# A change to a kernel

A Trainium2 kernel in raw Bass. Each change is traced through the code before it is run; then its result is given, and at the end why.

## The inputs

From the reference program:

~~~python
kernel_name = 'mk_cond_resid_d1_seqx_r2_bba3f0'
_drawn_inputs = setup_inputs
def setup_inputs(seed: int=0):
    np.random.seed(seed)
    _w = jnp.asarray
    def _rec_inputs():
        import jax
        import jax.numpy as jnp
        _rk = jax.random.key(seed)
        x = -0.000125 + 0.9999 * jax.random.normal(jax.random.fold_in(_rk, 1), (16, 512, 512), jnp.float32)
        _lenS = 512 - jax.random.randint(jax.random.fold_in(_rk, 7), (16,), 0, max(1, 512 // 4) + 1, jnp.int32)
        _lenS2 = 512 - jax.random.randint(jax.random.fold_in(_rk, 8), (16,), 0, max(1, 512 // 4) + 1, jnp.int32)
        cond_1024 = -0.00493535 + 1.00056 * jax.random.normal(jax.random.fold_in(_rk, 11), (16, 512), jnp.float32)
        return (x, cond_1024)
    x, cond_1024 = _rec_inputs()
    def _L0_cond_setup():
        import jax, jax.numpy as jnp
        import numpy as np
        import math
        N, T, D, H = (64, 256, 512, 512)
        key = jax.random.key(seed)
        k1, k2, k3, k4 = jax.random.split(key, 4)
        x = jax.random.normal(k1, (N, T, D), dtype=jnp.float32)
        h0 = jax.random.normal(k2, (N, H), dtype=jnp.float32)
        Wx = jax.random.normal(k3, (D, 4 * H), dtype=jnp.float32) / math.sqrt(D)
        Wh = jax.random.normal(k4, (H, 4 * H), dtype=jnp.float32) / math.sqrt(H)
        b = jnp.zeros((4 * H,), dtype=jnp.float32)
        return {'x': x, 'h0': h0, 'Wx': Wx, 'Wh': Wh, 'b': b}
    _L0_cond_all = _L0_cond_setup()
    _L0_cond_in = {k: v for k, v in _L0_cond_all.items() if k in ('Wx', 'Wh', 'b')}
    del _L0_cond_all
    return {'x': x, 'cond_1024': cond_1024, 'L0_cond_Wx': _L0_cond_in['Wx'], 'L0_cond_Wh': _L0_cond_in['Wh'], 'L0_cond_b': _L0_cond_in['b']}
def setup_inputs(seed=0):
    import zlib
    import numpy as np
    out = dict(_drawn_inputs(seed))
    spreads = {'L0_cond_b': (0.0, 0.1)}
    factors = {}
    for name, (base, spread) in spreads.items():
        noise = np.random.default_rng([zlib.crc32(name.encode()), seed]).standard_normal(out[name].shape)
        drawn = base * np.exp(spread * noise) if base else spread * noise
        out[name] = jnp.asarray(drawn.astype(out[name].dtype))
    for name, factor in factors.items():
        out[name] = (out[name] * factor).astype(out[name].dtype)
    return out
~~~

## The kernel

This version passes the check below.

~~~python
from contextlib import ExitStack
import concourse.bass as bass
from concourse import mybir
ALU = mybir.AluOpType
ACT = mybir.ActivationFunctionType
AX = mybir.AxisListType
F32 = mybir.dt.float32
F16 = mybir.dt.float16
BF16 = mybir.dt.bfloat16
I32 = mybir.dt.int32
TINY = 2.0 ** -60
G, Q, C, B = 4, 4, 4, 16
NG = 2
CHUNK = 16
QUARTER = 4
QUARTERS = CHUNK // QUARTER
GATE_ORDER = (3, 1, 0, 2)
def lstm_kernel(nc, x, h0, wx, wh, bias, out):
    P, T = out.shape[0], out.shape[1]
    F = C * B
    CHUNKS = T // CHUNK
    HALF = CHUNK // 2
    GL = 256
    assert P == 128 and T % CHUNK == 0 and CHUNKS >= 2 and x.shape[1] == T // 2
    with ExitStack() as ctx:
        def sb(name, shape, dt):
            return ctx.enter_context(nc.sbuf_tensor(name, shape, dt))
        def psum(name, shape, dt):
            return ctx.enter_context(nc.psum_tensor(name, shape, dt))
        def sem(name):
            return ctx.enter_context(nc.semaphore(name))
        w32 = {k: sb(f"{k}32", [128, C, NG * Q, GL], F32) for k in ("wx", "wh")}
        w_high = {k: sb(f"{k}_high", [128, C, NG * Q, GL], F16) for k in ("wx", "wh")}
        w_low = {k: sb(f"{k}_low", [128, C, NG * Q, GL], F16) for k in ("wx", "wh")}
        b_rows = sb("b_rows", [128, NG, GL], F32)
        h0_feat = sb("h0_feat", [128, C, B], F32)
        ones = sb("ones", [128, 128], F32)
        ones_16 = sb("ones_16", [128, 128], BF16)
        w_tops = sb("w_tops", [128, 2, C], F32)
        tops = sb("tops", [128, 3], F32)
        bounds = sb("bounds", [128, 3], F32)
        exponents = sb("exponents", [128, 3], I32)
        scale_bits = sb("scale_bits", [128, 3], I32)
        inverse_bits = sb("inverse_bits", [128, 3], I32)
        wx_scale, wh_scale, h0_scale = (scale_bits[:, n:n + 1].bitcast(F32) for n in range(3))
        wx_inverse, wh_inverse = (inverse_bits[:, n:n + 1].bitcast(F32) for n in range(2))
        half_scale = sb("half_scale", [128, 2], F32)
        top_scale = sb("top_scale", [128, 1], F32)
        h0_cap = sb("h0_cap", [128, 1], F32)
        factors = sb("factors", [128, 4], F32)
        x_tops = sb("x_tops", [128, 4], F32)
        x_top = sb("x_top", [128, 1], BF16)
        x_bound = sb("x_bound", [128, 1], F32)
        x_exponent = sb("x_exponent", [128, 1], I32)
        x_scale_bits = sb("x_scale_bits", [128, 1], I32)
        acc_scale = sb("acc_scale", [128, 1], F32)
        scales = [sb(f"scales{i}", [128, 4], F32) for i in range(2)]
        inverses = [sb(f"inverses{i}", [128, 4], I32) for i in range(2)]
        x_ring = [sb(f"x_ring{i}", [128, CHUNK // 2, 2 * F], F32) for i in range(2)]
        x_halves = sb("x_halves", [128, CHUNK // 2, C, 2, 2 * B], F16)
        step_mask = sb("step_mask", [128, 2], F32)
        out_ring = [sb(f"out_ring{i}", [128, HALF, F], F32) for i in range(2)]
        h_halves = [sb(f"h_halves{i}", [128, C, 3, B], F16) for i in range(2)]
        h_feat = [sb(f"h_feat{i}", [128, C, B], F32) for i in range(2)]
        turned = [sb(f"turned{n}", [128, 8, 2, B], F32) for n in range(NG)]
        o_preact = [sb(f"o_preact{n}", [128, 2, B], F32) for n in range(NG)]
        gates = [[sb(f"gates{p}{n}", [128, 5, 2 * B], F32) for n in range(NG)] for p in range(2)]
        products = [sb(f"products{n}", [128, 2, 2 * B], F32) for n in range(NG)]
        o_gate = [sb(f"o_gate{n}", [128, 2 * B], F32) for n in range(NG)]
        acc = [psum(f"acc{p}", [128, NG, 512], F32) for p in range(2)]
        x_acc = [psum(f"x_acc{i}", [128, NG, GL], F32) for i in range(2)]
        wx_sums = acc[1][:, 1, 0:4]
        wh_sums = acc[0][:, 1, 0:4]
        mailbox = [psum(f"mailbox{n}", [128, 512], F32) for n in range(NG)]
        preact = [mailbox[n][:, 0:96].rearrange("p (k b) -> p k b", b=B) for n in range(NG)]
        cell = [mailbox[n][:, 128:128 + 2 * B] for n in range(NG)]
        x_sums = mailbox[1][:, 256:257]
        cell_tanh = [mailbox[n][:, 480:480 + 2 * B] for n in range(NG)]
        w_loaded = {k: [sem(f"{k}_loaded{c}") for c in range(C)] for k in ("wx", "wh")}
        b_loaded = sem("b_loaded")
        h0_loaded = sem("h0_loaded")
        x_loaded = [sem(f"x_loaded{i}") for i in range(2)]
        out_free = [sem(f"out_free{i}") for i in range(2)]
        ones_ready = sem("ones_ready")
        zeroed = sem("zeroed")
        dve_setup = sem("dve_setup")
        tops_ready = sem("tops_ready")
        sums_ready = sem("sums_ready")
        wx_scale_ready = sem("wx_scale_ready")
        wh_scale_ready = sem("wh_scale_ready")
        wx_high_done = sem("wx_high_done")
        wh_high_done = sem("wh_high_done")
        wx_low_done = sem("wx_low_done")
        wh_low_done = sem("wh_low_done")
        b_ready = sem("b_ready")
        x_tops_done = sem("x_tops_done")
        x_top_ready = sem("x_top_ready")
        x_sum_ready = sem("x_sum_ready")
        x_scale_ready = sem("x_scale_ready")
        scale_step = sem("scale_step")
        x_high_ready = sem("x_high_ready")
        x_ready = sem("x_ready")
        acc_opened = sem("acc_opened")
        bias_placed = sem("bias_placed")
        x_summed = sem("x_summed")
        acc_filled = sem("acc_filled")
        mask_cleared = sem("mask_cleared")
        mask_ready = sem("mask_ready")
        acc_ready = sem("acc_ready")
        turned_ready = sem("turned_ready")
        preact_ready = sem("preact_ready")
        gates_ready = sem("gates_ready")
        o_preact_ready = [sem(f"o_preact_ready{n}") for n in range(NG)]
        o_ready = sem("o_ready")
        products_ready = sem("products_ready")
        cell_ready = sem("cell_ready")
        cell_kept = sem("cell_kept")
        h_parts_ready = [sem(f"h_parts_ready{n}") for n in range(NG)]
        h_high_ready = sem("h_high_ready")
        h_feat_ready = sem("h_feat_ready")
        h_ready = sem("h_ready")
        out_ready = sem("out_ready")
        block = ctx.enter_context(nc.Block())
        @block.sync
        def _(sp):
            for c in range(C):
                sp.dma_start(w32["wx"][:, c, 0:Q], wx[:, c, 0:Q]).then_inc(w_loaded["wx"][c], 16)
            sp.dma_start(x_ring[0][:], x[:, 0:CHUNK // 2, :]).then_inc(x_loaded[0], 16)
            for c in range(C):
                sp.dma_start(w32["wh"][:, c, 0:Q], wh[:, c, 0:Q]).then_inc(w_loaded["wh"][c], 16)
            sp.dma_start(x_ring[1][:], x[:, CHUNK // 2:CHUNK, :]).then_inc(x_loaded[1], 16)
            for first in range(0, T, QUARTER):
                chunk, at = divmod(first, CHUNK)
                half, slot = divmod(at, HALF)
                sp.wait_ge(out_ready, first + QUARTER)
                sp.dma_start(out[:, first:first + QUARTER, :], out_ring[half][:, slot:slot + QUARTER]).then_inc(out_free[half], 16)
                if chunk + 2 < CHUNKS:
                    ahead = first // 2 + CHUNK
                    sp.dma_start(x_ring[chunk % 2][:, at // 2:at // 2 + QUARTER // 2], x[:, ahead:ahead + QUARTER // 2, :])\
                        .then_inc(x_loaded[chunk % 2], 16)
            for half in range(2):
                sp.wait_ge(out_free[half], 32 * CHUNKS + 1)
        @block.gpsimd
        def _(pool):
            pool.memset(ones[:], 1.0).then_inc(ones_ready, 1)
            pool.memset(ones_16[:], 1.0).then_inc(ones_ready, 1)
            for p in range(2):
                pool.memset(h_halves[p][:], 0.0).then_inc(zeroed, 1)
                for n in range(NG):
                    pool.memset(gates[p][n][:], 0.0).then_inc(zeroed, 1)
            for half in range(2):
                pool.memset(out_ring[half][:], 0.0).then_inc(out_free[half], 1)
            for parity in range(2):
                pool.memset(step_mask[:, parity:parity + 1], parity).then_inc(mask_cleared, 1)
            pool.wait_ge(mask_cleared, 2)
            for j in range(Q):
                for parity in range(2):
                    pool.memset(step_mask[32 * j:32 * j + B, parity:parity + 1], 1 - parity).then_inc(mask_ready, 1)
            pool.wait_ge(mask_ready, 2 * Q)
            for half in range(2):
                pool.wait_ge(out_free[half], 1)
            for t in range(T):
                pool.wait_ge(turned_ready, NG * t + 1)
                pool.tensor_tensor(o_preact[0][:], turned[0][:, 6:8, 0, :], turned[0][:, 6:8, 1, :], ALU.add)\
                    .then_inc(o_preact_ready[0], 1)
                par = t % 2
                following = (t + 1) // CHUNK % 2
                if t + 1 < T and (t + 1) % CHUNK == 0 or t == 0:
                    pool.wait_ge(x_scale_ready, (t + 1) // CHUNK + 1)
                for n in range(NG):
                    pool.wait_ge(o_ready, NG * t + n + 1)
                    pool.tensor_scalar(o_gate[n][:], gates[par][n][:, 4, :], 1.0, scales[following][:, 1:2], ALU.add, ALU.mult)\
                        .then_inc(h_parts_ready[n], 1)
        @block.scalar
        def _(act):
            for c in range(C):
                act.dma_start(w32["wx"][:, c, Q:], wx[:, c, Q:]).then_inc(w_loaded["wx"][c], 16)
            act.dma_start(h0_feat[:], h0).then_inc(h0_loaded, 16)
            for c in range(C):
                act.dma_start(w32["wh"][:, c, Q:], wh[:, c, Q:]).then_inc(w_loaded["wh"][c], 16)
            act.dma_start(b_rows[:], bias).then_inc(b_loaded, 16)
            def high_of_w(k, n, c, done):
                act.activation(w_high[k][:, c, :, 0:64], w32[k][:, c, :, 0:64], ACT.Copy, scale=scale_bits[:, n:n + 1].bitcast(F32))
                act.activation(w_high[k][:, c, :, 64:GL], w32[k][:, c, :, 64:GL], ACT.Copy, scale=half_scale[:, n:n + 1])\
                    .then_inc(done, 1)
            act.wait_ge(wx_scale_ready, 1)
            for c in range(C):
                high_of_w("wx", 0, c, wx_high_done)
            def high_of_x(chunk, q):
                two = slice(QUARTER // 2 * q, QUARTER // 2 * (q + 1))
                act.activation(x_halves[:, two, :, 0, :], x_ring[chunk % 2][:, two, :].rearrange("p t (c b) -> p t c b", b=2 * B),
                               ACT.Copy, scale=scales[chunk % 2][:, 0:1]).then_inc(x_high_ready, 1)
            rescale = [act.alloc_register(f"rescale{p}") for p in range(2)]
            b_scale = [act.alloc_register(f"b_scale{p}") for p in range(2)]
            act.wait_ge(wh_scale_ready, 1)
            high_of_w("wh", 1, 0, wh_high_done)
            act.wait_ge(x_loaded[0], 16)
            act.wait_ge(x_scale_ready, 1)
            high_of_x(0, 0)
            high_of_w("wh", 1, 1, wh_high_done)
            high_of_x(0, 1)
            high_of_w("wh", 1, 2, wh_high_done)
            high_of_w("wh", 1, 3, wh_high_done)
            act.reg_load(rescale[0], inverses[0][0:1, 3:4])
            act.reg_load(b_scale[0], scales[0][0:1, 3:4].bitcast(I32))
            def place_bias(pair):
                act.activation(x_acc[pair % 2][:], b_rows[:], ACT.Copy, scale=b_scale[2 * pair // CHUNK % 2]).then_inc(bias_placed, 1)
            def fill(t):
                act.activation(acc[t % 2][:, :, 0:GL], x_acc[t // 2 % 2][:], ACT.Copy, scale=step_mask[:, t % 2:t % 2 + 1])\
                    .then_inc(acc_filled, 1)
            act.wait_ge(b_ready, 1)
            act.wait_ge(acc_opened, 2 * NG + 2)
            place_bias(0)
            place_bias(1)
            act.wait_ge(mask_ready, 2 * Q)
            act.wait_ge(x_summed, 1)
            fill(0)
            for t in range(T):
                par = t % 2
                chunk, at = divmod(t, CHUNK)
                if t % 2 == 1 and t + 3 < T:
                    act.wait_ge(acc_filled, t + 1)
                    place_bias((t + 3) // 2)
                if t + 1 < T:
                    if t % 2 == 1:
                        act.wait_ge(x_summed, (t + 1) // 2 + 1)
                    fill(t + 1)
                def three_gates(n):
                    act.wait_ge(preact_ready, NG * t + n + 1)
                    act.activation(gates[par][n][:, 1:4, :], preact[n].rearrange("p (g c) b -> p g (c b)", c=2), ACT.Tanh,
                                   scale=rescale[chunk % 2]).then_inc(gates_ready, 1)
                def last_gate(n):
                    act.wait_ge(o_preact_ready[n], t + 1)
                    act.activation(gates[par][n][:, 4, :], o_preact[n][:].rearrange("p c b -> p (c b)"), ACT.Tanh,
                                   scale=rescale[chunk % 2]).then_inc(o_ready, 1)
                def tanh_of_cell(n):
                    act.wait_ge(cell_ready, NG * t + n + 1)
                    act.activation(cell_tanh[n], cell[n], ACT.Tanh, scale=0.5)\
                        .then_inc(h_parts_ready[n], 1)
                three_gates(0)
                last_gate(0)
                three_gates(1)
                tanh_of_cell(0)
                last_gate(1)
                tanh_of_cell(1)
                if chunk == 0 and at in (0, 1):
                    high_of_x(chunk, at + 2)
                if at in (11, 12, 13, 14) and chunk + 1 < CHUNKS:
                    if at == 11:
                        act.wait_ge(x_scale_ready, chunk + 2)
                        act.reg_load(rescale[(chunk + 1) % 2], inverses[(chunk + 1) % 2][0:1, 3:4])
                        act.reg_load(b_scale[(chunk + 1) % 2], scales[(chunk + 1) % 2][0:1, 3:4].bitcast(I32))
                        act.wait_ge(x_loaded[(chunk + 1) % 2], 16 + 16 * QUARTERS * ((chunk + 1) // 2))
                    high_of_x(chunk + 1, at - 11)
        @block.tensor
        def _(pe):
            pe.wait_ge(ones_ready, 2)
            pe.wait_ge(tops_ready, 1)
            pe.matmul(wx_sums[:, 0:1], ones[:], tops[:, 0:1], start=True, stop=True).then_inc(sums_ready, 1)
            pe.wait_ge(x_top_ready, 1)
            pe.matmul(x_sums, ones_16[:], x_top[:], start=True, stop=True).then_inc(x_sum_ready, 1)
            pe.wait_ge(tops_ready, 2)
            pe.matmul(wh_sums[:, 1:3], ones[:], tops[:, 1:3], start=True, stop=True).then_inc(sums_ready, 1)
            def input_part(pair, of):
                for c in of:
                    for half, w in ((0, w_high["wx"]), (1, w_high["wx"]), (0, w_low["wx"])):
                        for j in range(Q):
                            last = pe.matmul(x_acc[pair % 2][32 * j:32 * j + 32], x_halves[:, pair % (CHUNK // 2), c, half],
                                             w[:, c].rearrange("p (n q) g -> p q n g", q=Q)[:, j],
                                             start=False, stop=False, skip_group_check=True)
                return last
            def recurrent_low(par, n, of):
                for c in of:
                    for j in range(Q):
                        pe.matmul(acc[par][32 * j:32 * j + 32, n, 0:GL], h_halves[1 - par][:, c, 0:2], w_low["wh"][:, c, n * Q + j],
                                  start=False, stop=False, skip_group_check=True)
            def recurrent_high(par, n, of):
                for c in of:
                    for j in range(Q):
                        last = pe.matmul(acc[par][32 * j:32 * j + 32, n, 0:GL], h_halves[1 - par][:, c, 1:3], w_high["wh"][:, c, n * Q + j],
                                         start=False, stop=c == C - 1, skip_group_check=True)
                return last
            pe.wait_ge(wx_low_done, C)
            pe.wait_ge(zeroed, 6)
            for p in range(2):
                for n in range(NG):
                    for j in range(Q):
                        opened = pe.matmul(acc[p][32 * j:32 * j + 32, n, 0:GL], h_halves[0][:, 0, 0:2], w_high["wx"][:, 0, j],
                                           start=True, stop=False, skip_group_check=True)
                    opened.then_inc(acc_opened, 1)
            for i in range(2):
                for j in range(Q):
                    opened = pe.matmul(x_acc[i][32 * j:32 * j + 32], h_halves[0][:, 0, 0:2],
                                       w_high["wx"][:, 0].rearrange("p (n q) g -> p q n g", q=Q)[:, j],
                                       start=True, stop=False, skip_group_check=True)
                opened.then_inc(acc_opened, 1)
            pe.wait_ge(x_ready, 1)
            pe.wait_ge(bias_placed, 1)
            input_part(0, (0, 1, 2, 3)).then_inc(x_summed, 1)
            pe.wait_ge(bias_placed, 2)
            input_part(1, (0, 1))
            pe.wait_ge(acc_filled, 1)
            pe.wait_ge(h_ready, NG)
            for c in range(C):
                pe.wait_ge(wh_low_done, c + 1)
                recurrent_low(0, 0, (c,))
                first = recurrent_high(0, 0, (c,))
                recurrent_low(0, 1, (c,))
                second = recurrent_high(0, 1, (c,))
                if c == C - 1:
                    first.then_inc(acc_ready, 1)
                    second.then_inc(acc_ready, 1)
            for t in range(T):
                par = t % 2
                chunk, at = divmod(t, CHUNK)
                if t > 0:
                    pe.wait_ge(h_high_ready, NG * t + 1)
                    recurrent_low(par, 0, (0, 1))
                    recurrent_low(par, 1, (0, 1))
                    pe.wait_ge(h_ready, NG * t + 1)
                    recurrent_high(par, 0, (0, 1))
                    pe.wait_ge(h_high_ready, NG * t + 2)
                    recurrent_low(par, 0, (2, 3))
                    pe.wait_ge(h_ready, NG * t + 2)
                    recurrent_high(par, 0, (2, 3)).then_inc(acc_ready, 1)
                    recurrent_high(par, 1, (0, 1))
                    recurrent_low(par, 1, (2, 3))
                    recurrent_high(par, 1, (2, 3)).then_inc(acc_ready, 1)
                if at == 6 and chunk + 1 < CHUNKS:
                    pe.wait_ge(x_top_ready, chunk + 2)
                    pe.matmul(x_sums, ones_16[:], x_top[:], start=True, stop=True).then_inc(x_sum_ready, 1)
                if t + 1 < T:
                    pair = (t + 3) // 2
                    if 2 * pair >= T:
                        pe.wait_ge(acc_filled, t + 2)
                    elif t % 2 == 1:
                        if at == 13:
                            pe.wait_ge(x_ready, QUARTERS * (chunk + 1) + 1)
                        pe.wait_ge(bias_placed, pair + 1)
                        input_part(pair, (0,))
                        pe.wait_ge(acc_filled, t + 2)
                        input_part(pair, (1,))
                    else:
                        input_part(pair, (2,))
                        pe.wait_ge(acc_filled, t + 2)
                        input_part(pair, (3,)).then_inc(x_summed, 1)
        @block.vector
        def _(dve):
            count = [0]
            def then(ins):
                count[0] += 1
                ins.then_inc(dve_setup, 1)
                dve.wait_ge(dve_setup, count[0])
            def search_w(k, n, c):
                dve.wait_ge(w_loaded[k][c], 32)
                dve.tensor_reduce(w_tops[:, n, c:c + 1], w32[k][:, c], AX.XY, ALU.max, apply_absolute_value=True)\
                    .then_inc(dve_setup, 1)
                count[0] += 1
            def scale_of(sums, a, b):
                then(dve.tensor_scalar(bounds[:, a:b], sums[:, a:b], TINY, None, ALU.max))
                then(dve.tensor_scalar(exponents[:, a:b], bounds[:, a:b].bitcast(I32), 0x7F800000, None, ALU.bitwise_and))
                dve.tensor_scalar(scale_bits[:, a:b], exponents[:, a:b], -1.0, float((127 + 14 + 127) << 23), ALU.mult, ALU.add)
                then(dve.tensor_scalar(inverse_bits[:, a:b], exponents[:, a:b], float(-(14 << 23)), None, ALU.add))
            def low_of_w(k, n, c, high_done, done):
                dve.wait_ge(high_done, c + 1)
                dve.scalar_tensor_tensor(w_low[k][:, c, :, 0:64], w32[k][:, c, :, 0:64], scale_bits[:, n:n + 1].bitcast(F32),
                                         w_high[k][:, c, :, 0:64], ALU.mult, ALU.subtract)
                dve.scalar_tensor_tensor(w_low[k][:, c, :, 64:GL], w32[k][:, c, :, 64:GL], half_scale[:, n:n + 1],
                                         w_high[k][:, c, :, 64:GL], ALU.mult, ALU.subtract).then_inc(done, 1)
            for c in range(C):
                search_w("wx", 0, c)
            dve.wait_ge(dve_setup, count[0])
            dve.tensor_reduce(tops[:, 0:1], w_tops[:, 0], AX.X, ALU.max).then_inc(tops_ready, 1)
            dve.wait_ge(x_loaded[0], 16)
            dve.tensor_reduce(x_top[:], x_ring[0][:], AX.XY, ALU.max, apply_absolute_value=True).then_inc(x_top_ready, 1)
            dve.wait_ge(sums_ready, 1)
            scale_of(wx_sums, 0, 1)
            dve.tensor_scalar(half_scale[:, 0:1], wx_scale, 0.5, None, ALU.mult).then_inc(wx_scale_ready, 1)
            dve.wait_ge(h0_loaded, 16)
            then(dve.tensor_reduce(tops[:, 2:3], h0_feat[:], AX.XY, ALU.max, apply_absolute_value=True))
            dve.wait_ge(wx_scale_ready, 1)
            for c in range(C):
                search_w("wh", 1, c)
            dve.wait_ge(dve_setup, count[0])
            dve.tensor_reduce(tops[:, 1:2], w_tops[:, 1], AX.X, ALU.max).then_inc(tops_ready, 1)
            def x_bound_of():
                dve.tensor_scalar(x_bound[:], x_sums, TINY, None, ALU.max).then_inc(scale_step, 1)
            def x_exponent_of():
                dve.tensor_scalar(x_exponent[:], x_bound[:].bitcast(I32), 0x7F800000, None, ALU.bitwise_and).then_inc(scale_step, 1)
            def x_scale_of():
                dve.tensor_scalar(x_scale_bits[:], x_exponent[:], -1.0, float((127 + 14 + 127) << 23), ALU.mult, ALU.add)\
                    .then_inc(scale_step, 1)
            def acc_scale_of():
                dve.tensor_scalar(acc_scale[:], x_scale_bits[:].bitcast(F32), wx_scale, top_scale[:], ALU.mult, ALU.min)\
                    .then_inc(scale_step, 1)
            def scales_of(par):
                dve.tensor_scalar(scales[par][:], factors[:], acc_scale[:], None, ALU.mult).then_inc(scale_step, 1)
            def inverses_of(par):
                dve.tensor_scalar(inverses[par][:], scales[par][:].bitcast(I32), -1.0, float(254 << 23), ALU.mult, ALU.add)\
                    .then_inc(x_scale_ready, 1)
            dve.wait_ge(x_sum_ready, 1)
            x_bound_of()
            dve.wait_ge(scale_step, 1)
            x_exponent_of()
            dve.wait_ge(scale_step, 2)
            x_scale_of()
            low_of_w("wx", 0, 0, wx_high_done, wx_low_done)
            dve.wait_ge(sums_ready, 2)
            scale_of(wh_sums, 1, 3)
            dve.tensor_scalar(half_scale[:, 1:2], wh_scale, 0.5, None, ALU.mult).then_inc(wh_scale_ready, 1)
            low_of_w("wx", 0, 1, wx_high_done, wx_low_done)
            dve.tensor_scalar(top_scale[:], wh_scale, 2.0 ** 13, None, ALU.mult)
            dve.tensor_scalar(h0_cap[:], wh_scale, h0_scale, None, ALU.mult)
            dve.tensor_copy(factors[:, 0:1], wx_inverse)
            dve.tensor_scalar(factors[:, 1:2], wh_inverse, 0.5, None, ALU.mult)
            dve.tensor_copy(factors[:, 2:3], wh_inverse)
            then(dve.memset(factors[:, 3:4], 1.0))
            dve.wait_ge(scale_step, 3)
            acc_scale_of()
            dve.wait_ge(scale_step, 4)
            then(dve.tensor_scalar(acc_scale[:], acc_scale[:], h0_cap[:], None, ALU.min))
            scales_of(0)
            dve.wait_ge(scale_step, 5)
            inverses_of(0)
            low_of_w("wx", 0, 2, wx_high_done, wx_low_done)
            low_of_w("wx", 0, 3, wx_high_done, wx_low_done)
            dve.wait_ge(zeroed, 6)
            dve.wait_ge(x_scale_ready, 1)
            dve.tensor_scalar(h_halves[1][:, :, 1, :], h0_feat[:], scales[0][:, 2:3], None, ALU.mult).then_inc(h_high_ready, NG)
            dve.wait_ge(h_high_ready, NG)
            dve.scalar_tensor_tensor(h_halves[1][:, :, 2, :], h0_feat[:], scales[0][:, 2:3], h_halves[1][:, :, 1, :],
                                     ALU.mult, ALU.subtract).then_inc(h_ready, NG)
            dve.wait_ge(b_loaded, 16)
            dve.tensor_scalar(b_rows[:, :, 64:GL], b_rows[:, :, 64:GL], 0.5, None, ALU.mult).then_inc(b_ready, 1)
            def low_of_x(chunk, q):
                two = slice(QUARTER // 2 * q, QUARTER // 2 * (q + 1))
                halves = x_halves[:, two].rearrange("p t c s b -> p (t c) s b")
                dve.wait_ge(x_high_ready, QUARTERS * chunk + q + 1)
                dve.scalar_tensor_tensor(halves[:, :, 1, :], x_ring[chunk % 2][:, two, :].rearrange("p t (c b) -> p (t c) b", b=2 * B),
                                         scales[chunk % 2][:, 0:1], halves[:, :, 0, :], ALU.mult, ALU.subtract).then_inc(x_ready, 1)
            low_of_x(0, 0)
            for c in range(C):
                low_of_w("wh", 1, c, wh_high_done, wh_low_done)
            low_of_x(0, 1)
            for t in range(T):
                par = t % 2
                chunk, at = divmod(t, CHUNK)
                later = (chunk + 1) % 2
                following = (t + 1) // CHUNK % 2
                nth = [NG * t + n + 1 for n in range(NG)]
                def turn(n):
                    dve.wait_ge(acc_ready, nth[n])
                    dve.transpose(turned[n][:].rearrange("p g s b -> p (g s b)"), acc[par][:, n, 0:GL]).then_inc(turned_ready, 1)
                def add_three(n):
                    dve.wait_ge(turned_ready, nth[n])
                    dve.tensor_tensor(preact[n], turned[n][:, 0:6, 0, :], turned[n][:, 0:6, 1, :], ALU.add)\
                        .then_inc(preact_ready, 1)
                def add_last(n):
                    dve.tensor_tensor(o_preact[n][:], turned[n][:, 6:8, 0, :], turned[n][:, 6:8, 1, :], ALU.add)\
                        .then_inc(o_preact_ready[n], 1)
                def gate_products(n):
                    dve.wait_ge(gates_ready, nth[n])
                    dve.scalar_tensor_tensor(products[n][:], gates[par][n][:, 2:4, :], 1.0, gates[par][n][:, 0:2, :],
                                             ALU.add, ALU.mult).then_inc(products_ready, 1)
                def new_cell(n):
                    dve.wait_ge(products_ready, nth[n])
                    dve.scalar_tensor_tensor(cell[n], products[n][:, 0, :], 0.5, products[n][:, 1, :],
                                             ALU.mult, ALU.add).then_inc(cell_ready, 1)
                def keep_cell(n):
                    dve.scalar_tensor_tensor(gates[1 - par][n][:, 0, :], products[n][:, 0, :], 0.5, products[n][:, 1, :],
                                             ALU.mult, ALU.add).then_inc(cell_kept, 1)
                def high_of_h(n):
                    og, ct = (k.rearrange("p (c b) -> p c b", b=B) for k in (o_gate[n][:], cell_tanh[n]))
                    dve.wait_ge(h_parts_ready[n], 2 * (t + 1))
                    dve.tensor_tensor(h_halves[par][:, 2 * n:2 * n + 2, 1, :], og, ct, ALU.mult).then_inc(h_high_ready, 1)
                def full_h(n):
                    og, ct = (k.rearrange("p (c b) -> p c b", b=B) for k in (o_gate[n][:], cell_tanh[n]))
                    dve.tensor_tensor(h_feat[par][:, 2 * n:2 * n + 2, :], og, ct, ALU.mult).then_inc(h_feat_ready, 1)
                def low_of_h(n):
                    cs = slice(2 * n, 2 * n + 2)
                    dve.wait_ge(h_feat_ready, nth[n])
                    dve.tensor_tensor(h_halves[par][:, cs, 2, :], h_feat[par][:, cs, :], h_halves[par][:, cs, 1, :], ALU.subtract)\
                        .then_inc(h_ready, 1)
                turn(0)
                add_three(0)
                turn(1)
                gate_products(0)
                if at == 6 and chunk + 1 < CHUNKS:
                    dve.wait_ge(x_sum_ready, chunk + 2)
                add_three(1)
                new_cell(0)
                add_last(1)
                gate_products(1)
                high_of_h(0)
                new_cell(1)
                full_h(0)
                keep_cell(0)
                low_of_h(0)
                high_of_h(1)
                full_h(1)
                keep_cell(1)
                low_of_h(1)
                dve.wait_ge(cell_kept, NG * (t + 1))
                half, slot = divmod(at, HALF)
                if slot == 0:
                    dve.wait_ge(out_free[half], 32 * chunk + 1)
                x_now = x_ring[chunk % 2][:, at // 2, :].rearrange("p (c s b) -> p c s b", s=2, b=B)[:, :, at % 2, :]
                dve.scalar_tensor_tensor(out_ring[half][:, slot, :].rearrange("p (c b) -> p c b", b=B), h_feat[par][:],
                                         inverses[following][:, 2:3].bitcast(F32), x_now, ALU.mult, ALU.add).then_inc(out_ready, 1)
                if chunk == 0 and at in (1, 2):
                    low_of_x(chunk, at + 1)
                if chunk + 1 == CHUNKS:
                    continue
                if at in (1, 2, 3, 4):
                    if at == 1:
                        dve.wait_ge(x_loaded[later], 16 + 16 * QUARTERS * ((chunk + 1) // 2))
                    q = at - 1
                    dve.tensor_reduce(x_tops[:, q:q + 1], x_ring[later][:, QUARTER // 2 * q:QUARTER // 2 * (q + 1), :], AX.XY, ALU.max,
                                      apply_absolute_value=True).then_inc(x_tops_done, 1)
                elif at == 5:
                    dve.wait_ge(x_tops_done, QUARTERS * (chunk + 1))
                    dve.tensor_reduce(x_top[:], x_tops[:], AX.X, ALU.max).then_inc(x_top_ready, 1)
                elif at == 6:
                    x_bound_of()
                elif at == 7:
                    dve.wait_ge(scale_step, 5 * chunk + 6)
                    x_exponent_of()
                    dve.wait_ge(scale_step, 5 * chunk + 7)
                    x_scale_of()
                elif at == 8:
                    dve.wait_ge(scale_step, 5 * chunk + 8)
                    acc_scale_of()
                elif at == 9:
                    dve.wait_ge(scale_step, 5 * chunk + 9)
                    scales_of(later)
                elif at == 10:
                    dve.wait_ge(scale_step, 5 * chunk + 10)
                    inverses_of(later)
                elif at in (12, 13, 14, 15):
                    low_of_x(chunk + 1, at - 12)
def kernel(**inputs):
    import numpy as np
    from concourse import bacc
    from concourse.bass_utils import run_bass_kernel_spmd
    nc = bacc.Bacc("TRN2", target_bir_lowering=False, num_devices=1)
    x = np.asarray(inputs["x"])
    T = x.shape[1]
    def features_first(a):
        return a.reshape(B, -1, Q, C, 32).transpose(2, 4, 1, 3, 0).reshape(128, -1, C * B)
    def weight_tiles(w):
        w = w.reshape(Q, C, 32, G, Q, NG, 2, 32)[:, :, :, GATE_ORDER]
        return w.transpose(0, 2, 1, 5, 4, 3, 6, 7).reshape(128, C, NG * Q, 256)
    def bias_rows(b):
        rows = b.reshape(G, Q, NG, 2, 32)[list(GATE_ORDER)].transpose(1, 2, 0, 3, 4).reshape(Q, 1, NG, 256)
        return rows.repeat(2 * B, axis=1).reshape(128, NG, 256)
    laid = {
        "x": features_first(x).reshape(128, T // 2, 2, C, B).transpose(0, 1, 3, 2, 4).reshape(128, T // 2, 2 * C * B),
        "h0": features_first(np.asarray(inputs["cond_1024"])[:, None]).reshape(128, C, B),
        "wx": weight_tiles(np.asarray(inputs["L0_cond_Wx"])),
        "wh": weight_tiles(np.asarray(inputs["L0_cond_Wh"])),
        "b": bias_rows(np.asarray(inputs["L0_cond_b"])),
    }
    arrays, args = {}, []
    for name, a in laid.items():
        a = np.ascontiguousarray(a)
        arrays[f"in_{name}"] = a
        args.append(nc.dram_tensor(f"in_{name}", a.shape, mybir.dt.from_np(a.dtype), kind="ExternalInput").ap())
    args.append(nc.dram_tensor("out_0", (128, T, C * B), F32, kind="ExternalOutput").ap())
    lstm_kernel(nc, *args)
    r = run_bass_kernel_spmd(nc, [arrays], core_ids=[0])
    y = np.asarray(r.results[0]["out_0"])
    return np.ascontiguousarray(y.reshape(Q, 32, T, C, B).transpose(4, 2, 0, 3, 1).reshape(B, T, Q * C * 32))
~~~

## The check

Each version is built for the chip and then run in the instruction-level simulator with its race detector on. The run must end, and the outputs must be finite and agree with the reference within bounds. A version can fail by a data race, a semaphore race, a deadlock, NaN or inf, wrong values, a read of memory that it has not written, or a refusal by the build. The simulator fills memory that was never written with NaN and refuses most reads of bytes that still belong to an earlier tile. The race detector takes semaphore waits and drains, with what follows from them, as order. Queue order serves between TensorE's matmuls and transposes, except in the row-tile case below; on another engine it does not order a compute instruction's write after an earlier compute instruction's read, whatever the distance. It also counts as data races, when nothing orders them, two engines on one PSUM bank and 32-partition quadrant, reads included; two matmuls from different row tiles of one tiling mode into one bank and quadrant; and two Pool instructions in which different Q7 cores both read or both write the same 16 partitions, the cores being counted from each operand's start partition. A wait on an engine's compute instruction covers its earlier compute instructions. Most reads of SBUF or PSUM bytes last written under another tensor's name are refused, padding included.

## Change 1, to the kernel above

~~~diff
--- before.py
+++ after.py
@@ -14,6 +14,7 @@
 CHUNK = 16
 QUARTER = 4
 QUARTERS = CHUNK // QUARTER
+PE_LOW = 3
 GATE_ORDER = (3, 1, 0, 2)
 def lstm_kernel(nc, x, h0, wx, wh, bias, out):
     P, T = out.shape[0], out.shape[1]
@@ -36,6 +37,9 @@
         h0_feat = sb("h0_feat", [128, C, B], F32)
         ones = sb("ones", [128, 128], F32)
         ones_16 = sb("ones_16", [128, 128], BF16)
+        diagonal = sb("diagonal", [128, 128], I32)
+        minus_unit = sb("minus_unit", [128, 128], F16)
+        wx_units = [sb(f"wx_unit{k}", [128, 128], F32) for k in range(2)]
         w_tops = sb("w_tops", [128, 2, C], F32)
         tops = sb("tops", [128, 3], F32)
         bounds = sb("bounds", [128, 3], F32)
@@ -68,13 +72,18 @@
         products = [sb(f"products{n}", [128, 2, 2 * B], F32) for n in range(NG)]
         o_gate = [sb(f"o_gate{n}", [128, 2 * B], F32) for n in range(NG)]
         acc = [psum(f"acc{p}", [128, NG, 512], F32) for p in range(2)]
-        x_acc = [psum(f"x_acc{i}", [128, NG, GL], F32) for i in range(2)]
-        wx_sums = acc[1][:, 1, 0:4]
-        wh_sums = acc[0][:, 1, 0:4]
+        x_accs = psum("x_accs", [128, 2, NG, GL], F32)
+        x_acc = [x_accs[:, i] for i in range(2)]
         mailbox = [psum(f"mailbox{n}", [128, 512], F32) for n in range(NG)]
         preact = [mailbox[n][:, 0:96].rearrange("p (k b) -> p k b", b=B) for n in range(NG)]
         cell = [mailbox[n][:, 128:128 + 2 * B] for n in range(NG)]
+        wx_sums = mailbox[0][:, 256:260]
         x_sums = mailbox[1][:, 256:257]
+        wh_sums = mailbox[0][:, 260:264]
+        rooms = [acc[p][:].rearrange("p b (q g) -> p b q g", g=GL) for p in range(2)]
+        rooms.append(x_accs[:].rearrange("p b n g -> p b n g"))
+        room_of = (0, 1, 2, 0, 1, 0)
+        room_free = (0, 0, 0, 1, 2, 4)
         cell_tanh = [mailbox[n][:, 480:480 + 2 * B] for n in range(NG)]
         w_loaded = {k: [sem(f"{k}_loaded{c}") for c in range(C)] for k in ("wx", "wh")}
         b_loaded = sem("b_loaded")
@@ -91,6 +100,12 @@
         wx_high_done = sem("wx_high_done")
         wh_high_done = sem("wh_high_done")
         wx_low_done = sem("wx_low_done")
+        wx_last_high = sem("wx_last_high")
+        wx_last_low = sem("wx_last_low")
+        diagonal_ready = sem("diagonal_ready")
+        minus_ready = sem("minus_ready")
+        units_ready = sem("units_ready")
+        low_placed = sem("low_placed")
         wh_low_done = sem("wh_low_done")
         b_ready = sem("b_ready")
         x_tops_done = sem("x_tops_done")
@@ -100,7 +115,6 @@
         scale_step = sem("scale_step")
         x_high_ready = sem("x_high_ready")
         x_ready = sem("x_ready")
-        acc_opened = sem("acc_opened")
         bias_placed = sem("bias_placed")
         x_summed = sem("x_summed")
         acc_filled = sem("acc_filled")
@@ -144,6 +158,7 @@
         def _(pool):
             pool.memset(ones[:], 1.0).then_inc(ones_ready, 1)
             pool.memset(ones_16[:], 1.0).then_inc(ones_ready, 1)
+            pool.iota(diagonal[:], [[1, 128]], base=0, channel_multiplier=-1).then_inc(diagonal_ready, 1)
             for p in range(2):
                 pool.memset(h_halves[p][:], 0.0).then_inc(zeroed, 1)
                 for n in range(NG):
@@ -159,6 +174,10 @@
             pool.wait_ge(mask_ready, 2 * Q)
             for half in range(2):
                 pool.wait_ge(out_free[half], 1)
+            pool.wait_ge(units_ready, 2)
+            for cols, scale in ((slice(0, 64), scale_bits[:, 0:1].bitcast(F32)), (slice(64, GL), half_scale[:, 0:1])):
+                pool.tensor_scalar(w_high["wx"][:, C - 1, :, cols], w32["wx"][:, C - 1, :, cols], scale, None, ALU.mult)\
+                    .then_inc(wx_last_high, 1)
             for t in range(T):
                 pool.wait_ge(turned_ready, NG * t + 1)
                 pool.tensor_tensor(o_preact[0][:], turned[0][:, 6:8, 0, :], turned[0][:, 6:8, 1, :], ALU.add)\
@@ -183,38 +202,55 @@
                 act.activation(w_high[k][:, c, :, 0:64], w32[k][:, c, :, 0:64], ACT.Copy, scale=scale_bits[:, n:n + 1].bitcast(F32))
                 act.activation(w_high[k][:, c, :, 64:GL], w32[k][:, c, :, 64:GL], ACT.Copy, scale=half_scale[:, n:n + 1])\
                     .then_inc(done, 1)
-            act.wait_ge(wx_scale_ready, 1)
-            for c in range(C):
-                high_of_w("wx", 0, c, wx_high_done)
             def high_of_x(chunk, q):
                 two = slice(QUARTER // 2 * q, QUARTER // 2 * (q + 1))
                 act.activation(x_halves[:, two, :, 0, :], x_ring[chunk % 2][:, two, :].rearrange("p t (c b) -> p t c b", b=2 * B),
                                ACT.Copy, scale=scales[chunk % 2][:, 0:1]).then_inc(x_high_ready, 1)
             rescale = [act.alloc_register(f"rescale{p}") for p in range(2)]
             b_scale = [act.alloc_register(f"b_scale{p}") for p in range(2)]
+            def place_bias(pair):
+                act.activation(x_acc[pair % 2], b_rows[:], ACT.Copy, scale=b_scale[2 * pair // CHUNK % 2]).then_inc(bias_placed, 1)
+            def fill(t):
+                act.activation(acc[t % 2][:, :, 0:GL], x_acc[t // 2 % 2], ACT.Copy, scale=step_mask[:, t % 2:t % 2 + 1])\
+                    .then_inc(acc_filled, 1)
+            def take_low(k):
+                c, n = divmod(k, NG)
+                act.wait_ge(low_placed, k + 1)
+                act.activation(w_low["wx"][:, c, n * Q:(n + 1) * Q].rearrange("p (b q) g -> p b q g", q=2), rooms[room_of[k]], ACT.Copy)\
+                    .then_inc(wx_low_done, 1)
+            act.wait_ge(wx_scale_ready, 1)
+            high_of_w("wx", 0, 0, wx_high_done)
+            high_of_w("wx", 0, 1, wx_high_done)
+            take_low(0)
+            high_of_w("wx", 0, 2, wx_high_done)
+            take_low(1)
+            take_low(2)
+            take_low(3)
+            act.wait_ge(b_loaded, 16)
+            act.activation(b_rows[:, :, 64:GL], b_rows[:, :, 64:GL], ACT.Copy, scale=0.5).then_inc(b_ready, 1)
             act.wait_ge(wh_scale_ready, 1)
             high_of_w("wh", 1, 0, wh_high_done)
+            take_low(4)
             act.wait_ge(x_loaded[0], 16)
             act.wait_ge(x_scale_ready, 1)
             high_of_x(0, 0)
-            high_of_w("wh", 1, 1, wh_high_done)
-            high_of_x(0, 1)
-            high_of_w("wh", 1, 2, wh_high_done)
-            high_of_w("wh", 1, 3, wh_high_done)
+            act.wait_ge(zeroed, 6)
+            act.activation(h_halves[1][:, :, 1, :], h0_feat[:], ACT.Copy, scale=scales[0][:, 2:3]).then_inc(h_high_ready, NG)
             act.reg_load(rescale[0], inverses[0][0:1, 3:4])
             act.reg_load(b_scale[0], scales[0][0:1, 3:4].bitcast(I32))
-            def place_bias(pair):
-                act.activation(x_acc[pair % 2][:], b_rows[:], ACT.Copy, scale=b_scale[2 * pair // CHUNK % 2]).then_inc(bias_placed, 1)
-            def fill(t):
-                act.activation(acc[t % 2][:, :, 0:GL], x_acc[t // 2 % 2][:], ACT.Copy, scale=step_mask[:, t % 2:t % 2 + 1])\
-                    .then_inc(acc_filled, 1)
             act.wait_ge(b_ready, 1)
-            act.wait_ge(acc_opened, 2 * NG + 2)
+            act.wait_ge(wx_low_done, 3)
             place_bias(0)
             place_bias(1)
+            high_of_w("wh", 1, 1, wh_high_done)
+            take_low(5)
+            high_of_w("wh", 1, 2, wh_high_done)
+            high_of_x(0, 1)
             act.wait_ge(mask_ready, 2 * Q)
             act.wait_ge(x_summed, 1)
+            act.wait_ge(wx_low_done, 2 * PE_LOW)
             fill(0)
+            high_of_w("wh", 1, 3, wh_high_done)
             for t in range(T):
                 par = t % 2
                 chunk, at = divmod(t, CHUNK)
@@ -259,8 +295,29 @@
             pe.matmul(wx_sums[:, 0:1], ones[:], tops[:, 0:1], start=True, stop=True).then_inc(sums_ready, 1)
             pe.wait_ge(x_top_ready, 1)
             pe.matmul(x_sums, ones_16[:], x_top[:], start=True, stop=True).then_inc(x_sum_ready, 1)
+            def place_low(k):
+                c, n = divmod(k, NG)
+                room = rooms[room_of[k]]
+                if room_free[k] > 0:
+                    pe.wait_ge(wx_low_done, room_free[k])
+                for unit, cols in enumerate((slice(0, 64), slice(64, GL))):
+                    for b in range(2):
+                        q = n * Q + 2 * b
+                        pe.matmul(room[:, b, :, cols], wx_units[unit][:], w32["wx"][:, c, q:q + 2, cols], start=unit == 0, stop=False,
+                                  skip_group_check=True)
+                pe.wait_ge(wx_high_done, c + 1)
+                for b in range(2):
+                    q = n * Q + 2 * b
+                    last = pe.matmul(room[:, b], minus_unit[:], w_high["wx"][:, c, q:q + 2], start=False, stop=True, skip_group_check=True)
+                last.then_inc(low_placed, 1)
+            pe.wait_ge(minus_ready, 1)
+            pe.wait_ge(units_ready, 2)
+            for k in range(4):
+                place_low(k)
             pe.wait_ge(tops_ready, 2)
             pe.matmul(wh_sums[:, 1:3], ones[:], tops[:, 1:3], start=True, stop=True).then_inc(sums_ready, 1)
+            for k in range(4, 2 * PE_LOW):
+                place_low(k)
             def input_part(pair, of):
                 for c in of:
                     for half, w in ((0, w_high["wx"]), (1, w_high["wx"]), (0, w_low["wx"])):
@@ -280,23 +337,15 @@
                         last = pe.matmul(acc[par][32 * j:32 * j + 32, n, 0:GL], h_halves[1 - par][:, c, 1:3], w_high["wh"][:, c, n * Q + j],
                                          start=False, stop=c == C - 1, skip_group_check=True)
                 return last
-            pe.wait_ge(wx_low_done, C)
             pe.wait_ge(zeroed, 6)
-            for p in range(2):
-                for n in range(NG):
-                    for j in range(Q):
-                        opened = pe.matmul(acc[p][32 * j:32 * j + 32, n, 0:GL], h_halves[0][:, 0, 0:2], w_high["wx"][:, 0, j],
-                                           start=True, stop=False, skip_group_check=True)
-                    opened.then_inc(acc_opened, 1)
-            for i in range(2):
-                for j in range(Q):
-                    opened = pe.matmul(x_acc[i][32 * j:32 * j + 32], h_halves[0][:, 0, 0:2],
-                                       w_high["wx"][:, 0].rearrange("p (n q) g -> p q n g", q=Q)[:, j],
-                                       start=True, stop=False, skip_group_check=True)
-                opened.then_inc(acc_opened, 1)
             pe.wait_ge(x_ready, 1)
             pe.wait_ge(bias_placed, 1)
-            input_part(0, (0, 1, 2, 3)).then_inc(x_summed, 1)
+            pe.wait_ge(wx_low_done, 4)
+            input_part(0, (0, 1))
+            pe.wait_ge(wx_last_low, 1)
+            input_part(0, (3,))
+            pe.wait_ge(wx_low_done, 2 * PE_LOW)
+            input_part(0, (2,)).then_inc(x_summed, 1)
             pe.wait_ge(bias_placed, 2)
             input_part(1, (0, 1))
             pe.wait_ge(acc_filled, 1)
@@ -334,6 +383,8 @@
                     if 2 * pair >= T:
                         pe.wait_ge(acc_filled, t + 2)
                     elif t % 2 == 1:
+                        if t == 1:
+                            pe.wait_ge(x_ready, 2)
                         if at == 13:
                             pe.wait_ge(x_ready, QUARTERS * (chunk + 1) + 1)
                         pe.wait_ge(bias_placed, pair + 1)
@@ -361,24 +412,27 @@
                 then(dve.tensor_scalar(exponents[:, a:b], bounds[:, a:b].bitcast(I32), 0x7F800000, None, ALU.bitwise_and))
                 dve.tensor_scalar(scale_bits[:, a:b], exponents[:, a:b], -1.0, float((127 + 14 + 127) << 23), ALU.mult, ALU.add)
                 then(dve.tensor_scalar(inverse_bits[:, a:b], exponents[:, a:b], float(-(14 << 23)), None, ALU.add))
-            def low_of_w(k, n, c, high_done, done):
-                dve.wait_ge(high_done, c + 1)
+            def low_of_w(k, n, c, done):
                 dve.scalar_tensor_tensor(w_low[k][:, c, :, 0:64], w32[k][:, c, :, 0:64], scale_bits[:, n:n + 1].bitcast(F32),
                                          w_high[k][:, c, :, 0:64], ALU.mult, ALU.subtract)
                 dve.scalar_tensor_tensor(w_low[k][:, c, :, 64:GL], w32[k][:, c, :, 64:GL], half_scale[:, n:n + 1],
                                          w_high[k][:, c, :, 64:GL], ALU.mult, ALU.subtract).then_inc(done, 1)
+            dve.wait_ge(diagonal_ready, 1)
+            dve.tensor_scalar(minus_unit[:], diagonal[:], 0.0, -1.0, ALU.is_equal, ALU.mult).then_inc(minus_ready, 1)
             for c in range(C):
                 search_w("wx", 0, c)
             dve.wait_ge(dve_setup, count[0])
             dve.tensor_reduce(tops[:, 0:1], w_tops[:, 0], AX.X, ALU.max).then_inc(tops_ready, 1)
-            dve.wait_ge(x_loaded[0], 16)
-            dve.tensor_reduce(x_top[:], x_ring[0][:], AX.XY, ALU.max, apply_absolute_value=True).then_inc(x_top_ready, 1)
+            dve.wait_ge(h0_loaded, 16)
+            then(dve.tensor_reduce(tops[:, 2:3], h0_feat[:], AX.XY, ALU.max, apply_absolute_value=True))
             dve.wait_ge(sums_ready, 1)
             scale_of(wx_sums, 0, 1)
             dve.tensor_scalar(half_scale[:, 0:1], wx_scale, 0.5, None, ALU.mult).then_inc(wx_scale_ready, 1)
-            dve.wait_ge(h0_loaded, 16)
-            then(dve.tensor_reduce(tops[:, 2:3], h0_feat[:], AX.XY, ALU.max, apply_absolute_value=True))
+            dve.tensor_scalar(wx_units[0][:], diagonal[:], 0.0, wx_scale, ALU.is_equal, ALU.mult).then_inc(units_ready, 1)
             dve.wait_ge(wx_scale_ready, 1)
+            dve.tensor_scalar(wx_units[1][:], diagonal[:], 0.0, half_scale[:, 0:1], ALU.is_equal, ALU.mult).then_inc(units_ready, 1)
+            dve.wait_ge(x_loaded[0], 16)
+            dve.tensor_reduce(x_top[:], x_ring[0][:], AX.XY, ALU.max, apply_absolute_value=True).then_inc(x_top_ready, 1)
             for c in range(C):
                 search_w("wh", 1, c)
             dve.wait_ge(dve_setup, count[0])
@@ -404,11 +458,9 @@
             x_exponent_of()
             dve.wait_ge(scale_step, 2)
             x_scale_of()
-            low_of_w("wx", 0, 0, wx_high_done, wx_low_done)
             dve.wait_ge(sums_ready, 2)
             scale_of(wh_sums, 1, 3)
             dve.tensor_scalar(half_scale[:, 1:2], wh_scale, 0.5, None, ALU.mult).then_inc(wh_scale_ready, 1)
-            low_of_w("wx", 0, 1, wx_high_done, wx_low_done)
             dve.tensor_scalar(top_scale[:], wh_scale, 2.0 ** 13, None, ALU.mult)
             dve.tensor_scalar(h0_cap[:], wh_scale, h0_scale, None, ALU.mult)
             dve.tensor_copy(factors[:, 0:1], wx_inverse)
@@ -422,16 +474,11 @@
             scales_of(0)
             dve.wait_ge(scale_step, 5)
             inverses_of(0)
-            low_of_w("wx", 0, 2, wx_high_done, wx_low_done)
-            low_of_w("wx", 0, 3, wx_high_done, wx_low_done)
-            dve.wait_ge(zeroed, 6)
-            dve.wait_ge(x_scale_ready, 1)
-            dve.tensor_scalar(h_halves[1][:, :, 1, :], h0_feat[:], scales[0][:, 2:3], None, ALU.mult).then_inc(h_high_ready, NG)
+            dve.wait_ge(wx_last_high, 2)
+            low_of_w("wx", 0, C - 1, wx_last_low)
             dve.wait_ge(h_high_ready, NG)
             dve.scalar_tensor_tensor(h_halves[1][:, :, 2, :], h0_feat[:], scales[0][:, 2:3], h_halves[1][:, :, 1, :],
                                      ALU.mult, ALU.subtract).then_inc(h_ready, NG)
-            dve.wait_ge(b_loaded, 16)
-            dve.tensor_scalar(b_rows[:, :, 64:GL], b_rows[:, :, 64:GL], 0.5, None, ALU.mult).then_inc(b_ready, 1)
             def low_of_x(chunk, q):
                 two = slice(QUARTER // 2 * q, QUARTER // 2 * (q + 1))
                 halves = x_halves[:, two].rearrange("p t c s b -> p (t c) s b")
@@ -440,8 +487,8 @@
                                          scales[chunk % 2][:, 0:1], halves[:, :, 0, :], ALU.mult, ALU.subtract).then_inc(x_ready, 1)
             low_of_x(0, 0)
             for c in range(C):
-                low_of_w("wh", 1, c, wh_high_done, wh_low_done)
-            low_of_x(0, 1)
+                dve.wait_ge(wh_high_done, c + 1)
+                low_of_w("wh", 1, c, wh_low_done)
             for t in range(T):
                 par = t % 2
                 chunk, at = divmod(t, CHUNK)
@@ -507,7 +554,7 @@
                 x_now = x_ring[chunk % 2][:, at // 2, :].rearrange("p (c s b) -> p c s b", s=2, b=B)[:, :, at % 2, :]
                 dve.scalar_tensor_tensor(out_ring[half][:, slot, :].rearrange("p (c b) -> p c b", b=B), h_feat[par][:],
                                          inverses[following][:, 2:3].bitcast(F32), x_now, ALU.mult, ALU.add).then_inc(out_ready, 1)
-                if chunk == 0 and at in (1, 2):
+                if chunk == 0 and at in (0, 1, 2):
                     low_of_x(chunk, at + 1)
                 if chunk + 1 == CHUNKS:
                     continue
~~~

### Trace

1. The diff in order.
   - Constant `PE_LOW = 3`; SBUF `diagonal` (I32), `minus_unit` (F16), two `wx_units` (F32), each [128,128].
   - PSUM: `x_acc0/1` become one tensor `x_accs` [128,2,NG,GL]; `wx_sums`/`wh_sums` move from `acc` to `mailbox[0]`; `rooms`, `room_of`, `room_free` are added.
   - Semaphores: six added (`wx_last_high`, `wx_last_low`, `diagonal_ready`, `minus_ready`, `units_ready`, `low_placed`); `acc_opened` removed.
   - Pool: an iota, and the high part of `wx` for c=3.
   - ACT: `take_low`, bias halving, h0's high part, reordered setup.
   - PE: `place_low`; the opening matmuls go; `input_part(0)` is split; a `t == 1` wait.
   - DVE: builds the units, keeps `low_of_w` only for wx c=3 and wh; waits move; `low_of_x(0, 1)` moves into t=0.

2. Space and PSUM shapes. SBUF grows by 512+256+1024 = 1792 bytes per partition, small beside the weights' 128 KiB. PSUM: `acc` 2×2 banks, `x_accs` 2, mailboxes 2, in all 8. `x_accs[:, i]` is 2×256×4 = 2048 bytes, one whole bank. The largest `place_low` output is `room[:, b]`, 512 fp32 columns, exactly one bank; the units write 128 and 384 columns. These fit.

3. Operand legality. The iota writes int32 SBUF on Pool. `tensor_scalar(wx_units[0][:], diagonal[:], 0.0, wx_scale, ALU.is_equal, ALU.mult)` has one fp32 pointer scalar, and its int32 input is converted to fp32. `place_low` pairs F32 with F32 and F16 with F16. Pool's `tensor_scalar` touches SBUF only. `take_low` reads two PSUM banks on ACT and writes fp16 to SBUF, where the narrow-write rule of PSUM does not apply. Legal.

4. Are the units ready and written first? DVE waits `diagonal_ready` 1, writes `minus_unit` (+1 `minus_ready`). `wx_units[0]` reads `scale_bits[:,0:1]`, whose write lies before the `then(... inverse_bits ...)` wait. `wx_units[1]` follows `dve.wait_ge(wx_scale_ready, 1)`, which covers `half_scale`. PE waits `minus_ready` 1 and `units_ready` 2; DVE had already waited for every `w_loaded["wx"]`, so w32 is covered too. Closed by those waits.

5. Rooms by hand, k = 0..5, (c,n) = (0,0),(0,1),(1,0),(1,1),(2,0),(2,1); rooms 0,1,2,0,1,0.
   - k=3 reuses room 0: waits `wx_low_done` 1 = `take_low(0)`.
   - k=4 reuses room 1: waits 2 = `take_low(1)`.
   - k=5 reuses room 0: waits 4 = `take_low(3)`.
   - `take_low(k)` waits `low_placed` k+1. ACT issues k in order, so each count has one meaning. No PE write meets an ACT read of the same bank.

6. What does a room hold? For each b, unit 0 with `start=True` clears bank b's bits and writes columns 0:64 of both q; unit 1 finds clear bits and overwrites 64:256; `minus_unit` then adds -high over all 512 columns. Result: scaled w minus high. The scale is a power of two (exponent bits only), so the difference is exact in fp32 and small enough for fp16. The destination `n * Q:(n + 1) * Q` split as (b q) matches q = n*Q + 2b + {0,1}. All bytes that ACT reads are written.

7. Suspicion: with the opening matmuls gone, does `start=False` accumulate on the bias? The Trainium skill's PSUM page states that any matmul write sets the bits of its columns and that ACT writes leave them. k=5 leaves every column of `acc[0]` set, k=4 of `acc[1]`, k=2 of `x_accs`, over 128 partitions. No `start=True` reaches those banks afterwards, since the sums moved to `mailbox[0]`. So the placed bias and filled values are added to. Closed.

8. `x_accs` handover. `place_bias(0)` follows `act.wait_ge(wx_low_done, 3)`, hence `take_low(2)` has finished, and that followed `low_placed` 3. PE's next write there waits `bias_placed` 1; pair 1 waits 2, in the other bank. `fill(0)` writes `acc[0]` after `wx_low_done` 6, so after `take_low(5)`; the same wait covers room 1 before `fill(1)`. `fill(0)` reads bank 0 of `x_accs` after `x_summed` 1 while PE works in bank 1.

9. `mailbox[0]`: `wx_sums` takes column 256; wh writes columns 261:263. The wh matmul waits `tops_ready` 2, incremented after DVE's awaited read of `wx_sums`, so neither race nor bank conflict. DVE reads wh after `sums_ready` 2. Steady-state columns 0:96, 128:160, 480:512 are untouched.

10. wx c=3. Pool waits `units_ready` 2 (covers w32, `scale_bits[:,0:1]`, `half_scale[:,0:1]`) and writes disjoint columns 0:64 and 64:256 from partition 0, so the Q7 cores coincide. DVE waits `wx_last_high` 2, writes the low part, +1 `wx_last_low`. PE waits that before `input_part(0, (3,))`. c=0,1 wait `wx_low_done` 4, c=2 waits 6; `place_low` waited `wx_high_done` for each c. All four c are used once.

11. h0 on ACT. `act.wait_ge(x_scale_ready, 1)` covers `scales[0]` and, through DVE, `h0_loaded`; `zeroed` 6 precedes the write. The +2 on `h_high_ready` is now ACT's while later ones are DVE's: can a wait be met by either? DVE waits `h_high_ready` 2 before any increment of its own, and PE's first wait is 3. No ambiguity. That same DVE wait also supplies the removed `zeroed` and `x_scale_ready` waits transitively.

12. Bias. ACT waits `b_loaded` 16, halves 64:GL in place, then waits `b_ready` 1 before `place_bias`. DVE no longer touches `b_rows`.

13. Suspicion: does the setup deadlock? ACT: high 0, 1, take 0, high 2, takes 1–3, bias, then `wh_scale_ready`. That needs `sums_ready` 2, which PE gives after k=3, which needs only `wx_high_done` 2 and take 0. `x_top` now follows the units, and PE waits for it before k=0; DVE does not wait on PE in between, beyond `sums_ready` 1, already issued. ACT then takes 4, waits `x_scale_ready` (DVE's own chain), takes 5 (for 4 and 5 PE needs `wx_high_done` 3 and `wx_low_done` 4) and waits `x_summed` 1. That needs `x_ready` 1 (after `high_of_x(0, 0)` and h0, both earlier on ACT), `wx_last_low` and count 6. wh c=3 high comes after `fill(0)`; PE wants `wh_low_done` 4 only after `acc_filled` 1. No cycle.

14. x quarters in chunk 0. `low_of_x(0, 1)` runs at t=0's end; ACT's `high_of_x(0, 1)` precedes its loop. Pair 2 at t=1 needs it: `pe.wait_ge(x_ready, 2)`. DVE reaches it without PE's t=1 input work. Quarter 2 comes at DVE t=1, before pair 4 at PE t=5, which has waited later `h_ready` values. Quarter 3 comes at t=2 for pair 6 at t=9. At t=13 the count of 5 still equals four chunk-0 quarters plus one.

15. Weighing. No fault was found. The riskiest access is `input_part`/`recurrent_*` accumulating with `start=False` in banks opened only by `place_low`; the full-column, 128-partition coverage of k=2, 4, 5 closes it, with `act.wait_ge(wx_low_done, 3)` and `2 * PE_LOW` ordering ACT's overwrites. The remaining doubt is the builder's acceptance of the new operand forms. The forecast is a pass.

Verdict before the run: it passes the check (chance of passing: 85 in 100).

### Result

The version passed the check. It also gave the right result on a Trainium2 chip.

## Why change 1 passed

A near version failed with a data race:

~~~text
PsumBankConflict: PSUM bank conflict (core 0): PE WRITE(mailbox1) and the earlier DVE READ(mailbox1) both use PSUM bank 7, partitions 0-31, and nothing orders them: the earlier instruction is DVE instruction #21 and engine PE is only synchronized with DVE instructions through #20.
[cut]
~~~

From that version to this one (the hunks that bear on the fault; 5 others are left out):

~~~diff
--- before.py
+++ after.py
@@ -80,5 +80,5 @@
         wx_sums = mailbox[0][:, 256:260]
         x_sums = mailbox[1][:, 256:257]
-        wh_sums = mailbox[1][:, 260:264]
+        wh_sums = mailbox[0][:, 260:264]
         rooms = [acc[p][:].rearrange("p b (q g) -> p b q g", g=GL) for p in range(2)]
         rooms.append(x_accs[:].rearrange("p b n g -> p b n g"))
~~~

The easiest place to break is the setup sums that moved into the mailboxes. DVE's `x_bound_of()` reads `x_sums`, which is `mailbox[1][:, 256:257]`. PE issues the `wh_sums` matmul after `pe.wait_ge(tops_ready, 2)`, whose second increment comes from the `tops[:, 1:2]` reduction. `x_bound_of()` follows that reduction on DVE, so the wait does not cover it.

The near version had `wh_sums = mailbox[1][:, 260:264]`, the same bank at other columns. Its message names a PE write and a DVE read of mailbox1, with PE synchronized only through #20. Counting DVE's compute instructions in the printed version, the `tops[:, 1:2]` reduction is number 20 and `x_bound_of()` number 21. The message does not print the PE instruction, but the `wh_sums` matmul is the likely one.

The passing line is `wh_sums = mailbox[0][:, 260:264]`. The earlier DVE read in that bank is `bounds` from `wx_sums`, number 8 in the same count, which `tops_ready` 2 covers. DVE reads the new sums only after `sums_ready` 2. The rule, from the check and the Trainium skill's PSUM page, is that two engines collide by bank and quadrant, not by address.

The accumulation without opening matmuls also holds, because `place_low` sets the bits of every column of the `acc` and `x_accs` banks first.

The trace in hindsight. Step 9 decided the place where the near version broke: it put the wh write in `mailbox[0]` and ordered it after the read of `wx_sums` through `tops_ready` 2. It did not mention that `x_bound_of()` reads mailbox1 unordered with that write, so the reason for choosing this bank stayed unsaid. Step 15 ranked accumulation as the riskiest access instead; step 7 closes that correctly. Recounts agree: 8 banks, 1792 bytes, room waits 1, 2 and 4, `h_high_ready` first awaited by PE at 3, pairs 2, 4 and 6 at t = 1, 5 and 9. The result settles the doubt in step 15 about whether the builder accepts the new operand forms, and the chip run also gave right values.

To carry over. When scratch results move between PSUM banks, list every other engine's access to the new bank, whatever its columns, and check that the writer's wait covers the last of them. A wait on a compute instruction's increment covers that instruction and its engine's earlier compute instructions, not the next read on the same queue.
